# A change to a kernel

A Trainium2 kernel in raw Bass. Each change is traced through the code before it is run; then its result is given, and at the end why.

## The inputs

From the reference program:

~~~python
kernel_name = 'mk_prb_d4_jaxref_r8_775e81'
~~~

The reference program's inputs, by name, type and shape:

~~~text
L0_attn_inputs: float32 [16, 256, 128]
L0_attn_W_in: float32 [128, 512]
L0_attn_K_conv: float32 [4, 1, 256]
L0_attn_b_conv: float32 [256]
L0_attn_W_x: float32 [128, 96]
L0_attn_W_dt: float32 [64, 256]
L0_attn_b_dt: float32 [256]
L0_attn_A_log: float32 [256, 16]
L0_attn_D: float32 [256]
L0_attn_W_out: float32 [256, 128]
L0_attn_b_out: float32 [128]
L0_ffn_norm_weight: float32 [128]
L0_ffn_router_weight: float32 [16, 128]
L0_ffn_router_bias: float32 [16]
L0_ffn_fc1_weight: float32 [12, 512, 128]
L0_ffn_fc1_bias: float32 [12, 512]
L0_ffn_fc2_weight: float32 [12, 128, 512]
L0_ffn_fc2_bias: float32 [12, 128]
L0_ffn_constant_vectors: float32 [2, 128]
L1_attn_Wq: float32 [128, 128]
L1_attn_bq: float32 [128]
L1_attn_Wk: float32 [128, 128]
L1_attn_bk: float32 [128]
L1_attn_Wv: float32 [128, 128]
L1_attn_bv: float32 [128]
L1_attn_Wo: float32 [128, 128]
L1_attn_bo: float32 [128]
L1_ffn_w1: float32 [8, 352, 128]
L1_ffn_w2: float32 [8, 128, 352]
L1_ffn_w3: float32 [8, 352, 128]
L1_ffn_new_w1: float32 [1, 352, 128]
L1_ffn_new_w2: float32 [1, 128, 352]
L1_ffn_new_w3: float32 [1, 352, 128]
L1_ffn_gate_weight: float32 [8, 128]
L1_ffn_new_gate_weight: float32 [1, 128]
L1_ffn_gate_bias: float32 [1]
L2_attn_w_qkv: float32 [128, 384]
L2_attn_b_qkv: float32 [384]
L2_attn_a_q: float32 [8, 16]
L2_attn_b_q: float32 [16, 8]
L2_attn_a_v: float32 [8, 16]
L2_attn_b_v: float32 [16, 8]
L2_attn_w_proj: float32 [128, 128]
L2_attn_b_proj: float32 [128]
L2_ffn_ln_g: float32 [128]
L2_ffn_ln_b: float32 [128]
L2_ffn_attn_w: float32 [128, 128]
L2_ffn_attn_b: float32 [128]
L2_ffn_gate_w: float32 [128, 8]
L2_ffn_w1: float32 [8, 128, 512]
L2_ffn_b1: float32 [8, 512]
L2_ffn_w2: float32 [8, 512, 128]
L2_ffn_b2: float32 [8, 128]
L2_ffn_next_w: float32 [128, 128]
L2_ffn_next_b: float32 [128]
L3_attn_ln_g: float32 [128]
L3_attn_ln_b: float32 [128]
L3_attn_W_in: float32 [128, 640]
L3_attn_b_in: float32 [640]
L3_attn_W_out: float32 [256, 128]
L3_attn_b_out: float32 [128]
L3_attn_gamma_q: float32 [128]
L3_attn_beta_q: float32 [128]
L3_attn_gamma_k: float32 [128]
L3_attn_beta_k: float32 [128]
L3_ffn_wg: float32 [128, 8]
L3_ffn_w1: float32 [8, 128, 512]
L3_ffn_b1: float32 [8, 512]
L3_ffn_w2: float32 [8, 512, 128]
L3_ffn_b2: float32 [8, 128]
~~~

## The kernel

This version passes the check below. Parts that the changes do not touch are left out, as marked.

~~~python
from collections import namedtuple
from contextlib import ExitStack, contextmanager
import concourse.bass as bass
from concourse import mybir
F32 = mybir.dt.float32
BF16 = mybir.dt.bfloat16
I32 = mybir.dt.int32
ALU = mybir.AluOpType
ACT = mybir.ActivationFunctionType
AX_X = mybir.AxisListType.X
P = 128
D = 128
BATCH, T = 16, 256
N = BATCH * T
NT = N // P
QT = T // P
HEADS = 16
# ... lines 18 to 23 left out
DI, DS, DTR, TAPS = 256, 16, 64, 4
# ... lines 25 to 49 left out
def section(nc, title, *names):
    sems = [nc.alloc_semaphore(f"{title}_{n}") for n in names]
    with ExitStack() as ctx:
        def sb(name, shape, dt=F32):
            return ctx.enter_context(nc.sbuf_tensor(f"{title}_{name}", shape, dt))
# ... lines 55 to 59 left out
def setup(nc, g, t, x_in):
    with section(nc, "setup", "filled", "consts") as s, nc.Block() as block:
        @block.sync
        def _(sp):
# ... lines 64 to 68 left out
        def _(pool):
            for b, v in ((g.ident, 0.0), (g.ident_b, 0.0), (g.neg_b, 0.0), (g.ones_b, 1.0), (g.before, 0.0),
                         (g.ones_row, 1.0), (g.zeros, 0.0)):
                nc.gpsimd.memset(b[:], v).then_inc(s.filled, 1)
            nc.gpsimd.memset(g.blank[:], 0.0).then_inc(s.filled, 1)
            nc.gpsimd.memset(g.xn_row[:, :, D:ROW], 0.0).then_inc(s.filled, 1)
            pool.wait_ge(s.filled, 9)
# ... lines 76 to 87 left out
def normalise(nc, g, title, src, dst, dst_t, scale_col=None, bias_col=None, pool_job=None,
# ... lines 89 to 93 left out
    with section(nc, title, "cols_in", "stats_done", "aggr_done", "var_ready", "std_ready", "rstd_step", "xn_ready",
                 "turned", "t_ready", "job_done", "router_in", "router_scaled", "zeroed", "logits_done", "row_in", "r2_step",
                 "r2_sqrt", "xr_ready", "centre_set", "centred", "w_ready", *ROUTE, *MIX) as s:
        W = s.sb("router", [P, max(n_exp, 1)])
# ... lines 98 to 101 left out
        std = s.sb("std", [P, NT])
        rstd = g.rstd
        inv = s.sb("inv", [P, NT])
# ... lines 105 to 113 left out
        job = beside(s, s.sb) if beside else None
# ... lines 115 to 117 left out
        with nc.Block() as block:
            @block.sync
            def _(sp):
# ... lines 121 to 125 left out
                if router is not None:
                    sp.dma_start(W[:], router).then_inc(s.router_in, 16)
# ... lines 128 to 154 left out
            def _(pool):
# ... lines 156 to 160 left out
            def _(dve):
# ... lines 162 to 183 left out
                if router_scale is not None:
                    dve.wait_ge(s.router_in, 32)
                    nc.vector.tensor_scalar(W[:], W[:], wc[:, 0:1], None, ALU.mult).then_inc(s.router_scaled, 1)
# ... lines 187 to 203 left out
            def _(pe):
# ... lines 205 to 249 left out
            def _(act):
                def roots():
                    act.wait_ge(s.var_ready, 1)
                    nc.scalar.activation(std[:], rstd[:], ACT.Sqrt).then_inc(s.std_ready, 1)
# ... lines 254 to 264 left out
                for b in range(NT // G):
                    if raw and b == 2:
                        act.wait_ge(s.centred, 1)
                        nc.scalar.copy(W[:], g.ps[:, LB - 1, 0:n_exp]).then_inc(s.w_ready, 1)
# ... lines 269 to 303 left out
def mamba_front(nc, g, t, u, gate_d, delta, bc_d, r, disp, ybuf, scattered, f):
    SHIFTS = ((1, 0), (0, -1), (2, 1), (3, 2))
    AT_COUNT, AT_SIGMOID = 3, 3
    CH = 512
    NCH = N // CH
    W = 2 * DS
    FROM, BESIDE = 6, 5
    GROUP, LAG = 8, 8
    with section(nc, "front", *ROUTE, "xz_ready", "gate_ready", "gate_out0", "gate_out1", "act_done", "biased",
# ... lines 313 to 324 left out
        with ExitStack() as early:
            job = routing(nc, g, s, lambda name, shape, dt=F32: early.enter_context(
                nc.sbuf_tensor(f"route0_{name}", shape, dt)), t, "route0", E0, 2, CAP0, FIRST_MLP0, r, banks=(4, 5),
# ... lines 328 to 340 left out
        with nc.Block() as block:
            @block.sync
            def _(sp):
# ... lines 344 to 362 left out
                for p in range(2):
                    sp.wait_ge(gate_out[p], BATCH // 2 * 16)
                    sp.wait_ge(bc_out[p], NCH // 2 * 16)
                sp.wait_ge(s.rows_set, 32)
            @block.gpsimd
            def _(pool):
# ... lines 369 to 387 left out
            def _(pe):
# ... lines 389 to 438 left out
            def _(act):
# ... lines 440 to 482 left out
            def _(dve):
                def take(ch):
# ... lines 485 to 489 left out
                    nc.vector.tensor_copy(bc[:, ch % 2], g.ps[0:W, bc_bank(ch), :]).then_inc(s.bc_done, 1)
# ... lines 491 to 536 left out
def mamba_scan(nc, g, t, u, gate_d, delta, bc_d, disp, ybuf, r, scattered, f):
# ... lines 538 to 543 left out
    RING, HELD, AHEAD, HELD_X = 3, 4, 3, 4
    NE, CT = E0 - FIRST_MLP0, CAP0 // P
    W2, B1, B2, WN = FC * P, 2 * FC * P, 2 * FC * P + FC, 2 * FC * P + FC + D
    FIRST, SPACING = NT - SCATTERED_IN_FRONT + 3, 7
# ... lines 548 to 551 left out
    NGRP = NT // GRP
# ... lines 553 to 558 left out
    with section(nc, "scan", *names, "skip_made", "zeroed", "du_ready", "bu_made",
# ... lines 560 to 579 left out
        rows_in, stored = s.sems[:NGRP], (s.stored0, s.stored1)
# ... lines 581 to 600 left out
        with nc.Block() as block:
            @block.sync
            def _(sp):
# ... lines 604 to 626 left out
                def load_tokens(e):
                    if e >= HELD_X:
                        sp.wait_ge(stored[e % 2], ((e - HELD_X) // 2 + 1) * CT * 16)
# ... lines 630 to 644 left out
                for q in range(NQ):
# ... lines 646 to 658 left out
                    if q == Q_LOAD:
                        for p in range(2):
                            sp.wait_ge(stored[p], NE // 2 * CT * 16)
# ... lines 662 to 669 left out
            def _(pool):
# ... lines 671 to 674 left out
                def give_back(e, i):
# ... lines 676 to 678 left out
                    pool.indirect_dma_start(ybuf, bass.IndirectOffsetOnAxis(ap=place, axis=0), eyo[:, e % 2, i, :], None,
                                            bounds_check=ybuf.shape[0] - 1, oob_is_err=False).then_inc(stored[e % 2], 16)
# ... lines 681 to 706 left out
            def _(pe):
# ... lines 708 to 808 left out
            def _(act):
# ... lines 810 to 874 left out
            def _(dve):
# ... lines 876 to 882 left out
                def product(q):
                    dve.wait_ge(s.scan_done, q + 1)
                    dve.wait_ge(c_in[q % HELD], (q // HELD + 1) * 16)
                    if q >= RING:
                        dve.wait_ge(s.sum_done, (q - RING + 1) * DC)
# ... lines 888 to 895 left out
                def take_result(e):
                    dve.wait_ge(s.y_ready, e + 1)
                    if e >= 2:
                        dve.wait_ge(stored[e % 2], e // 2 * CT * 16)
# ... lines 900 to 911 left out
SCATTERED_IN_FRONT = 28
# ... lines 913 to 923 left out
def scatter_choice(nc, pool, done, disp, g, r, n):
    k, i = divmod(n, NT)
    pool.indirect_dma_start(disp, bass.IndirectOffsetOnAxis(ap=r.scat_i[:, k, i:i + 1], axis=0), g.xn_row[:, i, :], None,
                            bounds_check=disp.shape[0] - 1, oob_is_err=False).then_inc(done, 16)
def routing(nc, g, s, sb, t, title, n_exp, top, cap, first, r, banks=(1, 2), scale=None):
# ... lines 929 to 963 left out
    def sync(sp):
        if title == "route1":
            sp.dma_start(bias[:], t["f1_gate_b"].to_broadcast([P, E])).then_inc(s.r_in, 16)
    def tensor(pe):
        pe.wait_ge(s.r_chosen, 1)
        ch = chosen[:].rearrange("p t e -> p (t e)")
        nc.tensor.matmul(g.ps[:, POS, 0:NT * E], g.before[:], ch, start=True, stop=True)
        nc.tensor.matmul(g.ps[:, TOT, 0:NT * E], g.ones_b[:], ch, start=True, stop=True).then_inc(s.r_pos, 1)
# ... lines 972 to 979 left out
    def vector(dve):
        vector_choice(dve)
        vector_place(dve)
# ... lines 983 to 1108 left out
    job = Names()
    job.sync, job.tensor, job.scalar, job.vector, job.gpsimd = sync, tensor, scalar, vector, gpsimd
    job.vector_choice, job.vector_place = vector_choice, vector_place
    return job
def route_and_mix(nc, g, s, sb, t, r, k, in_done, m_out, later_loads):
    job = routing(nc, g, s, sb, t, "route1", E1, 2, None, 0, r, scale=g.rstd[:])
    mix = lora_mix(nc, g, s, sb, k, in_done, m_out)
    def tensor(pe):
        job.tensor(pe)
        mix.tensor(pe)
    def vector(dve):
        job.vector_choice(dve)
        mix.first(dve)
        job.vector_place(dve)
        mix.last(dve)
# ... lines 1124 to 1127 left out
def grouped(nc, g, s, sb, disp, ybuf, r, w13, w2):
# ... lines 1129 to 1137 left out
    stored = (s.stored0, s.stored1)
# ... lines 1139 to 1144 left out
    def sync(sp):
        for j in range(AHEAD1, NJ):
            sp.wait_ge(stored[j % 2], ((j - AHEAD1) // 2 + 1) * 16)
            load_tokens(sp, j)
# ... lines 1149 to 1213 left out
    def vector(dve):
        def take(j):
            if j >= NJ:
                return
            dve.wait_ge(s.turned, j + 1)
            nc.vector.tensor_copy(xt[:, j % 2, :], g.ps[:, 4 * (j % 2), 0:P]).then_inc(s.xt_ready, 1)
        def gated(j):
            if j >= NJ:
                return
            p = j % 2
            dve.wait_ge(s.a_ready, j + 1)
            dve.wait_ge(s.ab_ready, j + 1)
            if j >= 2:
                dve.wait_ge(s.y_ready, j - 1)
            nc.vector.tensor_tensor(rows(h[:, p]), g.ps[:, 4 * p + 2, 0:NH * P], rows(a[:, p]), ALU.mult).then_inc(s.h_ready, 1)
        def give(j):
            if j < 0:
                return
            p = j % 2
            dve.wait_ge(s.y_ready, j + 1)
            if j >= 2:
                dve.wait_ge(stored[p], j // 2 * 16)
            nc.vector.tensor_scalar(yo[:, p, :], g.ps[:, 4 * p + 3, 0:D], xin[:, j % AHEAD1, WEIGHT:WEIGHT + 1], None,
                                    ALU.mult).then_inc(s.y_out, 1)
        take(0)
        take(1)
        gated(0)
        for j in range(NJ):
            give(j - 1)
            take(j + 2)
            gated(j + 1)
        give(NJ - 1)
    def gpsimd(pool):
        nc.gpsimd.memset(wc[:, :, :, H1:H1_WIDE], 0.0).then_inc(s.pads_set, 1)
        for j in range(NJ):
            pool.wait_ge(s.y_out, j + 1)
            pool.indirect_dma_start(ybuf, bass.IndirectOffsetOnAxis(ap=xin[:, j % AHEAD1, ID:ID + 1].bitcast(I32), axis=0),
                                    yo[:, j % 2, :], None, bounds_check=2 * N - 1,
                                    oob_is_err=False).then_inc(stored[j % 2], 16)
        for p in range(2):
            pool.wait_ge(stored[p], len(range(p, NJ, 2)) * 16)
    job = Names()
    job.sync, job.tensor, job.scalar, job.vector, job.gpsimd = sync, tensor, scalar, vector, gpsimd
    job.first_tokens = first_tokens
    return job
def layer1(nc, g, t, m_out):
    with ExitStack() as c:
# ... lines 1261 to 1264 left out
        r.tile_e = c.enter_context(nc.sbuf_tensor("tile_e", [1, TILES1], I32))
# ... lines 1266 to 1269 left out
        m = c.enter_context(section(nc, "moe1", "scattered", "weights_in"))
        r.scattered, r.weights_in = m.scattered, m.weights_in
        w13 = c.enter_context(nc.sbuf_tensor("grouped_w13", [P, E1, 2 * H1], F32))
        w2 = c.enter_context(nc.sbuf_tensor("grouped_w2", [P, E1, len(H1_CUTS) * D], F32))
# ... lines 1274 to 1276 left out
        def prologue(loads, fill):
            with section(nc, "mixes", "mix_in0", "mix_in1") as mixes:
# ... lines 1279 to 1285 left out
                normalise(nc, g, "norm1", g.x, g.xn, g.xn_t, router=t["f1_gate"], n_exp=E1, disp=disp, prefetch=prefetch,
                          pool_job=pool_job, raw=True, table=ACT.Sigmoid,
                          beside=lambda s, sb: route_and_mix(nc, g, s, sb, t, r, k, mixes.sems, m_out, weights))
# ... lines 1289 to 1291 left out
def layer3(nc, g, t, out):
    with ExitStack() as c:
        r = Names()
        r.rows_i = c.enter_context(nc.sbuf_tensor("rows3", [P, 1, NT], I32))
        r.scat_i = c.enter_context(nc.sbuf_tensor("places3", [P, 1, NT], I32))
        r.w = c.enter_context(nc.sbuf_tensor("w3", [P, 1, NT], F32))
        disp = nc.dram_tensor("disp3", (E3 * CAP3, ROW), F32, kind="Internal").ap()
        ybuf = nc.dram_tensor("ybuf3", (N, D), F32, kind="Internal").ap()
        r.r2 = c.enter_context(nc.sbuf_tensor("factor3", [P, NT], F32))
        r.row = None
        gated_and_experts(nc, g, t, out, disp, ybuf, r)
def gated_and_experts(nc, g, t, out, disp, ybuf, r):
# ... lines 1304 to 1309 left out
    FIRST = 31
    HELD = 3
    GRP = 4
    NGRP = NT // GRP
    RESULTS = FIRST + NC + 5
    S_BANK, U_BANK, Z_BANK, V_BANK, O_BANK, TY_BANK, H_BANK = 0, 1, 2, 3, 4, 5, 6
    names = [f"gathered{j}" for j in range(NGRP)]
    with section(nc, "gau", *ROUTE, *names, "w_in", "xs_ready", "turned", "xt_ready",
# ... lines 1318 to 1331 left out
        ex_in, ew_in, stored = (s.ex_in0, s.ex_in1, s.ex_in2), (s.ew_in0, s.ew_in1), (s.stored0, s.stored1)
# ... lines 1333 to 1343 left out
        job = routing(nc, g, s, s.sb, t, "route3", E3, 1, CAP3, 0, r, banks=(H_BANK, TY_BANK), scale=g.rstd[:])
        r2 = r.r2
# ... lines 1346 to 1370 left out
        with nc.Block() as block:
            @block.sync
            def _(sp):
# ... lines 1374 to 1376 left out
                def load_tokens(e):
                    if e >= HELD:
                        for p in range(2):
                            sp.wait_ge(stored[p], landed(p, e - HELD + 1))
# ... lines 1381 to 1390 left out
                for p in range(2):
                    sp.wait_ge(stored[p], landed(p, E3))
# ... lines 1393 to 1404 left out
            def _(pool):
# ... lines 1406 to 1411 left out
                for i in range(NT):
                    pool.indirect_dma_start(disp, bass.IndirectOffsetOnAxis(ap=r.scat_i[:, 0, i:i + 1], axis=0),
                                            g.xn_row[:, i, :], None, bounds_check=disp.shape[0] - 1,
# ... lines 1415 to 1417 left out
                for c in range(NC):
                    lo, n = CUTS[c % 2]
                    pool.wait_ge(s.y_out, c + 1)
                    for i in range(n):
                        place = exin[:, c // 2 % HELD, lo + i, ID:ID + 1].bitcast(I32)
                        pool.indirect_dma_start(ybuf, bass.IndirectOffsetOnAxis(ap=place, axis=0), eyo[:, c % 2, i, :],
                                                None, bounds_check=N - 1, oob_is_err=False).then_inc(stored[c % 2], 16)
            @block.tensor
            def _(pe):
# ... lines 1427 to 1534 left out
                for step in range(STEPS):
                    b, j = divmod(step, 4)
                    c = step - FIRST
# ... lines 1538 to 1554 left out
            def _(act):
                def scaled_rows(b):
# ... lines 1557 to 1560 left out
                    for i in range(QT):
                        tile = b * QT + i
                        ins = nc.scalar.activation(xs[:, b % 4, i, :], g.xn[:, tile, :], ACT.Copy,
                                                   scale=r2[:, tile:tile + 1])
# ... lines 1565 to 1616 left out
                for step in range(STEPS):
                    b, j = divmod(step, 4)
                    c = step - FIRST
# ... lines 1620 to 1630 left out
            def _(dve):
# ... lines 1632 to 1683 left out
                def take_result(c):
# ... lines 1685 to 1688 left out
                    if c >= 2:
                        dve.wait_ge(stored[c % 2], landed(c % 2, c // 2))
# ... lines 1691 to 1703 left out
                for step in range(STEPS):
                    b, j = divmod(step, 4)
                    c = step - FIRST
# ... lines 1707 to 1718 left out
                    for n in combined_at(step):
                        combine(n)
                for n in range(NGRP):
                    if combine_step(n) >= STEPS:
# ... lines 1723 to 1754 stand in the diff
            if ch >= BANKS:
                pe.wait_ge((s.p_low_q, s.p_low_k)[m], ch - BANKS + 1)
            nc.tensor.matmul(bank(ch, m), w[:, m, :], g.xn_t[:, ch * CH:(ch + 1) * CH], start=True,
                             stop=True).then_inc((s.p_yq, s.p_yk)[m], 1)
        def subtract_high(ch):
            if not 0 <= ch < NCH:
                return
            for m, high, left in ((0, s.p_high_q, s.p_rem_q), (1, s.p_high_k, s.p_rem_k)):
                pe.wait_ge(high, ch + 1)
                nc.tensor.matmul(bank(ch, m), g.neg_b[:], parts[:, ch % PB, HIGH[m]], start=False,
                                 stop=True, skip_group_check=True).then_inc(left, 1)
        def subtract_mid(ch):
            if not 0 <= ch < NCH:
                return
            for m, mid, left in ((0, s.p_mid_q, s.p_last_q), (1, s.p_mid_k, s.p_last_k)):
                pe.wait_ge(mid, ch + 1)
                nc.tensor.matmul(bank(ch, m), g.neg_b[:], parts[:, ch % PB, MID[m]], start=False,
                                 stop=True, skip_group_check=True).then_inc(left, 1)
        pe.wait_ge(s.p_w_in, 64)
# ... lines 1774 to 1786 stand in the diff
            dve.wait_ge(ready, ch + 1)
            if part is HIGH and ch >= PB:
                dve.wait_ge(stored[ch % PB], ch // PB * 32)
            nc.vector.tensor_scalar(parts[:, ch % PB, part[0]], bank(ch, 0), b[:, 0:1], None, ALU.add).then_inc(done, 1)
        dve.wait_ge(s.p_w_in, 64)
# ... lines 1792 to 1800 stand in the diff
                return
            act.wait_ge(ready, ch + 1)
            if part is HIGH and ch >= PB:
                act.wait_ge(stored[ch % PB], ch // PB * 32)
            nc.scalar.activation(parts[:, ch % PB, part[1]], bank(ch, 1), ACT.Identity, bias=b[:, 1:2]).then_inc(done, 1)
        act.wait_ge(s.p_w_in, 64)
        for ch in range(NCH + 2):
            take(ch - 2, s.p_last_k, LOW, s.p_low_k)
# ... lines 1809 to 1815 stand in the diff
              ybuf=None, r=None, dense=None):
    PAIRS = HEADS // 2
    NP = BATCH * PAIRS
    NG = HEADS // 4
    LEAD = 12
    RING = 4
    BUFS = 4
    KR, KM = 48, 50
    HR = P // 2
    W = 3 * P if causal else 2 * T
# ... lines 1826 to 1828 left out
    O_BANK = 6
    FILLS = BUFS + 3
    MID = (6 if moe else 4) * PAIRS
    GRP = 4
# ... lines 1833 to 1839 stand in the diff
                  "y_ready", "y_out", "stored0", "stored1", "combined"]
    if dense:
        names += ["fc_in", "fw_in0", "fw_in1", "f_r2", "f_sqrt", "f_xs", "f_turned", "f_x2", "f_att", "f_xa", "f_up", "f_act",
                  "f_y", "f_yt", "f_z", "f_zb", "f_zg", "f_added"]
    with section(nc, title, *names, *PROJECT, "w_in", "filled", "ones_set", "consts", "biased", "qk_in0", "qk_in1", "qk_in2", "qk_in3",
# ... lines 1845 to 1851 left out
        qs = s.sb("qs", [P, BUFS, PAIRS, T], BF16)
        ks = s.sb("ks", [P, BUFS, PAIRS, T], BF16)
        vx = s.sb("vx", [P, 2, QT, HEADS, P // 4])
        mb = s.sb("mb", [P, 2, PAIRS, 2 * (3 if causal else 2)])
# ... lines 1856 to 1860 left out
        mx_in = (s.mx_in0, s.mx_in1)
        gathered = s.sems[:NGRP]
        p_w = s.sb("p_w", [P, 2, D])
        p_b = s.sb("p_b", [P, 2])
        def weights(sp):
            for i in range(2):
                sp.dma_start(p_w[:, i, :], project[2 * i]).then_inc(s.p_w_in, 16)
                sp.dma_start(p_b[:, i:i + 1], project[2 * i + 1]).then_inc(s.p_w_in, 16)
            for dst, src in ((bo_s, bo), (wv_s, wv), (wo_s, wo), (bv_s, bv)):
                sp.dma_start(dst[:], src).then_inc(s.w_in, 16)
        def load_half(sp, b, half):
            tok, p, at = slice(b * T, (b + 1) * T), b % BUFS, half * HR
            for row, n in ((0, 3), (3, 2), (5, 1)):
                sp.dma_start(qs[at + row * HD:at + (row + n) * HD, p], q_parts[
# ... lines 1875 to 1883 stand in the diff
            nc.gpsimd.memset(mb[:], 0.0).then_inc(s.filled, 1)
            for p in range(2):
                nc.gpsimd.memset(vx[:, p], 0.0).then_inc(s.filled, 1)
# ... lines 1887 to 1901 left out
                        n_consts += 3
                pool.wait_ge(s.consts, n_consts)
            pool.wait_ge(s.filled, FILLS)
# ... lines 1905 to 1921 stand in the diff
            job = moe(s, s.sb)
        if dense:
            job = dense(s, s.sb)
        def m_slot(i):
            return 3 if i < BESIDE else (2 * (i - LEAD) + 1) % 3
        def s_slot(i):
            return 2 * i % 3
        steps = range(-LEAD, NP + PAIRS)
        def top(eng, b):
            eng.wait_ge(s.mt_ready, b + 1)
            for half in range(2):
                eng.dma_start(qs[half * HR + KR:half * HR + KM, b % BUFS],
                              mt[half * 2 * PAIRS:(half + 1) * 2 * PAIRS, b % 2, :]).then_inc(mx_in[b % 2], 16)
        with nc.Block() as block:
            @block.sync
            def _(sp):
                def load(b):
                    if b % 2 == 0:
# ... lines 1940 to 1951 stand in the diff
                        job.first_tokens(sp)
                    if b + BUFS < BATCH:
                        sp.wait_ge(s.s_ready, (b + 1) * PAIRS)
                        load(b + BUFS)
                    if (moe or dense) and (b + 1) * PAIRS == MID:
                        job.sync(sp)
            @block.gpsimd
            def _(pool):
# ... lines 1960 to 1984 left out
                if dense:
                    pool.wait_ge(s.w_in, 64)
                    pool.wait_ge(s.p_low_q, NCH)
                    for i in range(0, NT, 2):
                        nc.gpsimd.tensor_tensor(g.x[:, i:i + 2, :], g.x[:, i:i + 2, :],
                                                bo_s[:, None, :].to_broadcast([P, 2, D]), ALU.add).then_inc(s.biased, 2)
                    job.gpsimd(pool)
                if moe:
                    for n in range(2 * NT):
                        i, (k, tile) = n // 2, divmod(n, NT)
                        if n % 2 == 0:
                            if 1 <= i < NCH:
                                pool.wait_ge(s.p_low_q, i)
                            elif NCH <= i < NCH + LEAD // 3:
                                pool.wait_ge(s.m_taken, 3 * (i - NCH + 1))
                            elif i >= NCH + LEAD // 3:
                                pool.wait_ge(s.p_ready, 2 * (i - NCH - LEAD // 3) + 1)
                        if tile == 0:
                            mark(k)
                        if n == 2 * NCH:
                            pool.wait_ge(s.w_in, 64)
                        pool.indirect_dma_start(disp, bass.IndirectOffsetOnAxis(ap=r.scat_i[:, k, tile:tile + 1], axis=0),
                                                g.xn_row[:, tile, :], None, bounds_check=disp.shape[0] - 1,
                                                oob_is_err=False).then_inc(r.scattered, 16)
                        if 2 * NCH <= n < 2 * NCH + NT:
                            add_bias(n - 2 * NCH)
# ... lines 2011 to 2021 left out
            def _(pe):
                def maximum(i):
                    b, j = divmod(i, PAIRS)
                    p, step = b % BUFS, i - LEAD
                    if j == 0:
                        pe.wait_ge(qk_in[p], (b // BUFS + 1) * LOADS)
                    if step >= 1:
                        pe.wait_ge(s.p_ready, step)
                    elif 1 <= i < BESIDE:
                        pe.wait_ge(s.m_taken, i)
                    elif i >= 3 + BESIDE:
                        pe.wait_ge(s.m_taken, i - 2)
                    for q in range(QT):
                        lo, hi = ((0, P), (P, 3 * P))[q] if causal else (q * T, (q + 1) * T)
                        for half in range(2):
                            rows_of = slice(half * HR, half * HR + KR)
                            ins = nc.tensor.matmul(g.ps[:, 2 * m_slot(i) + half, lo:hi],
                                                   qs[rows_of, p, j, q * P:(q + 1) * P], ks[rows_of, p, j, 0:hi - lo],
                                                   start=True, stop=not causal)
                        if causal:
                            for h in range(2):
                                for half in range(2):
                                    rows_of = slice(half * HR, (half + 1) * HR)
                                    ins = nc.tensor.matmul(g.ps[:, 2 * m_slot(i) + half, hi - P + h * HR:hi],
                                                           half_eye[rows_of, h, :], ahead_k[rows_of, h, h * HR:P],
                                                           start=False, stop=h == 1)
                    ins.then_inc(s.m_ready, 1)
                def scores(i):
                    b, j = divmod(i, PAIRS)
                    p = b % BUFS
                    if j == 0:
                        pe.wait_ge(mx_in[b % 2], (b // 2 + 1) * 32)
                    if i + LEAD - 2 < NP:
                        pe.wait_ge(s.m_taken, i + LEAD - 1)
# ... lines 2056 to 2073 left out
                def values(gi, k):
                    b, jg = divmod(gi, NG)
# ... lines 2076 to 2082 left out
                    for r in range(4):
                        i, half = 2 * gi + r // 2, r % 2
                        ins = nc.tensor.matmul(g.ps[r * 32:(r + 1) * 32, O_BANK, q0:T],
                                               vx[:, b % 2, k, 4 * jg + r, :],
                                               pr[:, i % RING, half, k * T:k * T + T - q0],
# ... lines 2088 to 2090 left out
                def turn_outputs(b, q):
                    pe.wait_ge(s.o_taken, (b + 1) * NG)
# ... lines 2093 to 2098 left out
                    for gi in range(NG):
                        ins = nc.tensor.transpose(g.ps[:, MISC, gi * P:(gi + 1) * P],
                                                  ot[:, b % 2, gi, q * P:(q + 1) * P], g.ident[:])
                    ins.then_inc(s.ot_turned, 1)
                def turn_back(b):
                    pe.wait_ge(s.n_done, 2 * b + 2)
                    for q in range(QT):
                        ins = nc.tensor.transpose(g.ps[:, MISC, q * P:(q + 1) * P], on[:, q, :], g.ident[:])
                    ins.then_inc(s.back_turned, 1)
                def turn_maximum(b):
                    pe.wait_ge(s.nm_ready, b + 1)
                    if b >= 2:
                        pe.wait_ge(s.back_done, b - 1)
                    elif b == 1:
                        pe.wait_ge(s.vx_ready, 1)
                    for q in range(QT):
                        ins = nc.tensor.matmul(g.ps[0:4 * PAIRS, MISC, q * P:(q + 1) * P],
                                               m2[:, q].rearrange("p g a j -> p (g a j)"), g.ident_b[:],
                                               start=True, stop=True)
                    ins.then_inc(s.turned_nm, 1)
# ... lines 2119 to 2125 left out
                def project_out(b):
                    pe.wait_ge(s.back_done, b + 1)
                    pe.wait_ge(s.vx_ready, min(b + 3, BATCH))
                    for q in range(QT):
                        ins = nc.tensor.matmul(g.ps[:, MISC, q * D:(q + 1) * D], on_t[:, q * P:(q + 1) * P], wo_s[:],
                                               start=True, stop=True)
# ... lines 2132 to 2138 stand in the diff
                        pe.wait_ge(s.m_taken, MID + LEAD)
                        pe.wait_ge(s.p_ready, MID)
                        pe.wait_ge(s.o_taken, MID // 2 - 1)
                        pe.wait_ge(s.out_done, MID // PAIRS - 1)
# ... lines 2143 to 2150 stand in the diff
                        values(step // 2 - 1, step % 2)
                    if b >= 1 and j in (OT0, OT1):
                        turn_outputs(b - 1, j - OT0)
                    if b >= 1 and j == BACK:
                        turn_back(b - 1)
                    if 1 <= b + 1 < BATCH and j == TURN:
                        turn_maximum(b + 1)
# ... lines 2158 to 2162 left out
            def _(act):
                if dense:
                    job.root(act)
                parts.scalar(act)
                nc.scalar.preload_act_table(ACT.Exp)
                def exponent(i):
                    act.wait_ge(s.s_ready, i + 1)
                    if i >= RING:
                        act.wait_ge(s.pv_done, i // 2 - 1)
                    at = 2 * s_slot(i)
                    nc.scalar.activation(pr[:, i % RING], g.ps[:, at:at + 2, 0:W], ACT.Exp,
                                         scale=scale).then_inc(s.p_ready, 1)
                def take_outputs(gi):
                    act.wait_ge(s.pv_done, gi + 1)
                    nc.scalar.copy(ot[:, gi // NG % 2, gi % NG, :], g.ps[:, O_BANK, 0:T]).then_inc(s.o_taken, 1)
                for step in steps:
                    b, j = divmod(step, PAIRS)
                    if 4 <= step <= NP + 2 and step % 2 == 0:
                        take_outputs(step // 2 - 2)
# ... lines 2182 to 2187 stand in the diff
                        act.wait_ge(s.back_turned, b)
                        nc.scalar.copy(on_t[:], g.ps[:, MISC, 0:T]).then_inc(s.back_done, 1)
                    if 0 <= b + 1 < BATCH and j == TURN:
                        act.wait_ge(s.turned_nm, b + 2)
                        if b >= 1:
                            act.wait_ge(mx_in[(b + 1) % 2], (b - 1) // 2 * 32 + 32)
# ... lines 2194 to 2200 stand in the diff
                if dense:
                    job.variance(dve)
                dve.wait_ge(s.w_in, 64)
                def reduce(i):
                    b, j = divmod(i, PAIRS)
                    dve.wait_ge(s.m_ready, i + 1)
                    at = 2 * m_slot(i)
                    if causal:
                        v.tensor_reduce(mb[:, b % 2, j, :].rearrange("p (g n) -> p g n", g=2),
                                        g.ps[:, at:at + 2, 0:W].rearrange("p g (n k) -> p g n k", k=P),
                                        AX_X, ALU.max).then_inc(s.m_taken, 1)
                    else:
                        v.tensor_reduce(mb[:, b % 2, j, :],
                                        g.ps[:, at:at + 2, :].rearrange("p g (n k) -> p (g n) k", k=T),
                                        AX_X, ALU.max).then_inc(s.m_taken, 1)
                def split_maximum(b):
                    c = Chain(dve, s.m_step, b * (3 if causal else 1))
                    dve.wait_ge(s.m_taken, (b + 1) * PAIRS)
                    if b >= 1:
                        dve.wait_ge(s.turned_nm, b)
                    found = mb[:, b % 2].rearrange("p j (g n) -> p j g n", g=2)
                    if causal:
                        c.add(v.tensor_copy(m[:, :, :, 0], found[:, :, :, 0]))
                        c.step(v.tensor_tensor(m[:, :, :, 1], found[:, :, :, 1], found[:, :, :, 2], ALU.max))
                        found = m[:]
                    c.step(v.tensor_copy(m2[:, :, :, 0, :], found.rearrange("p j g n -> p n g j")))
                    v.tensor_tensor(m2[:, :, :, 1, :], found.rearrange("p j g n -> p n g j"), m2[:, :, :, 0, :],
                                    ALU.subtract).then_inc(s.nm_ready, 1)
                def normal(b, q):
                    dve.wait_ge(s.ot_turned, 2 * b + q + 1)
                    if b >= 1:
                        dve.wait_ge(s.back_turned, b)
                    o = g.ps[:, MISC, :].rearrange("p (h i) -> p h i", i=P // 4)
                    v.reciprocal(rc[:, q, :], o[:, :, HD]).then_inc(s.r_step, 1)
# ... lines 2235 to 2241 stand in the diff
                        job.factor(dve)
                    if (moe or dense) and step == MID:
                        dve.wait_ge(s.out_done, MID // PAIRS - 1)
                        job.vector(dve)
                    if BESIDE <= step + LEAD < NP:
                        reduce(step + LEAD)
                        if (step + LEAD) % PAIRS == PAIRS - 1:
                            split_maximum((step + LEAD) // PAIRS)
                    if b >= 1 and j in (OT0, OT1):
                        normal(b - 1, j - OT0)
                    if 0 <= b + 1 < BATCH and j == VALUES:
                        dve.wait_ge(s.v_ready, b + 2)
                        v.tensor_tensor(vx[:, (b + 1) % 2, :, :, 0:HD],
                                        g.ps[:, MISC, 0:QT * D].rearrange("p (k h d) -> p k h d", k=QT, h=HEADS),
                                        bv_s[:, None, :].to_broadcast([P, QT, D]).rearrange(
                                            "p k (h d) -> p k h d", h=HEADS), ALU.add).then_inc(s.vx_ready, 1)
                    if b >= 1 and j == OUT:
# ... lines 2259 to 2262 left out
                        if dense and step >= MID:
# ... lines 2264 to 2295 left out
    def tensor(pe):
        for i in range(2):
            pe.wait_ge(s.m_mixed, i + 1)
            nc.tensor.matmul(g.ps[:, weights[i], 0:P], w[:, i, :], mix[:, i, :], start=True, stop=True)
            if i == 0:
                ins = nc.tensor.matmul(g.ps[:, B_BANK, 0:1], mix[:, 0, :], bi[:, 0:1], start=True, stop=True)
            else:
                ins = nc.tensor.matmul(g.ps[:, B_BANK, P:2 * P], bi[:, 1:2].to_broadcast([P, P]), mix[:, 1, :],
                                       start=True, stop=True)
            ins.then_inc(s.m_both, 1)
# ... lines 2306 to 2317 left out
    job = Names()
    job.products, job.tensor, job.first, job.last = product, tensor, first, last
    return job
def attn2(nc, g, t, m):
    qp = nc.dram_tensor("q2_parts", (3, D, N), BF16, kind="Internal").ap()
    kp = nc.dram_tensor("k2_parts", (3, D, N), BF16, kind="Internal").ap()
    def prologue(loads, fill):
        normalise(nc, g, "norm2", g.x, g.xn, g.xn_t, prefetch=loads, pool_job=lambda pool, rows_done: fill(pool))
    attention(nc, g, "att2", prologue, (m.wq[:], m.bq[:], t["a2_wk"], t["a2_bk"]), m.wv[:], m.bv[:], t["a2_wo"],
              t["a2_bo"].to_broadcast([P, D]), qp, kp, False, HD ** -0.5,
              dense=lambda s, sb: dense_experts(nc, g, s, sb, t))
def dense_experts(nc, g, s, sb, t):
    MB, RUN = 2, N // 2 // E2
    C = MB * RUN
    CT = C // P
    W2, B1, B2, WN = FC * P, 2 * FC * P, 2 * FC * P + FC, 2 * FC * P + FC + 1
    H_BANK, A_BANK, Y_BANK, T_BANK, Z_BANK = 0, 4, 5, 6, 7
    w = sb("fw", [P, 2, WN])
    ht = sb("ht", [P, FC, C])
    aw = sb("aw", [P, D])
    nw = sb("nw", [P, D])
    ab = sb("ab", [P, 1])
    nb = sb("nb", [P, D])
    ln_g = sb("ln_g", [P, 1])
    ln_b = sb("ln_b", [P, 1])
    var = sb("var", [P, NT])
    std = sb("std", [P, NT])
    inv = sb("inv", [P, NT])
    r2 = sb("r2", [P, NT])
    xs = sb("xs", [P, E2, CT, D])
    x2 = sb("x2_t", [P, 2, C])
    xa = sb("xa", [P, 2, C])
    yt = sb("yt", [P, C])
    zb = sb("zb", [P, C])
    z = sb("z", [P, C])
# ... lines 2353 to 2365 left out
    def sync(sp):
        for e in range(2, E2):
            sp.wait_ge(s.f_yt, e - 1)
            load_weights(sp, e)
    def root(act):
        act.wait_ge(s.f_r2, 3)
        nc.scalar.activation(std[:], var[:], ACT.Sqrt).then_inc(s.f_sqrt, 1)
    def variance(dve):
        second_variance(nc, g, dve, s.f_r2, var)
    def factor(dve):
        second_root(nc, dve, s.f_r2, s.f_sqrt, var, std, inv, r2)
    def gpsimd(pool):
        pool.wait_ge(s.f_r2, 8)
        for e in range(E2):
            for i, tile in enumerate(tiles(e)):
                ins = nc.gpsimd.tensor_scalar(xs[:, e, i, :], g.xn[:, tile, :], r2[:, tile:tile + 1], None, ALU.mult)
# ... lines 2382 to 2473 left out
    def vector(dve):
        v = nc.vector
        def residual(e):
            if e >= E2:
                return
            dve.wait_ge(s.f_att, e + 1)
            if e >= 2:
                dve.wait_ge(s.f_up, (e - 1) * FC)
            v.scalar_tensor_tensor(out=xa[:, e % 2].rearrange("p (m t) -> p m t", m=MB),
                                   in0=g.ps[:, A_BANK, :].rearrange("p (m t) -> p m t", m=MB), scalar=ab[:, 0:1],
                                   in1=run_of(g.xn_t[:], e), op0=ALU.add, op1=ALU.add).then_inc(s.f_xa, 1)
        def result(e):
            dve.wait_ge(s.f_y, e + 1)
            if e >= 1:
                dve.wait_ge(s.f_z, e)
            v.tensor_scalar(yt[:], g.ps[:, Y_BANK, :], w[:, e % 2, B2:B2 + 1], None, ALU.add).then_inc(s.f_yt, 1)
        def following(e):
            if e < 0:
                return
            dve.wait_ge(s.f_z, e + 1)
            if e >= 1:
                dve.wait_ge(s.f_zg, e)
            v.tensor_tensor(zb[:].rearrange("p (k d) -> p k d", d=D),
                            g.ps[:, Z_BANK, :].rearrange("p (k d) -> p k d", d=D),
                            nb[:, None, :].to_broadcast([P, CT, D]), ALU.add).then_inc(s.f_zb, 1)
        def add(e):
            if e < 0:
                return
            dve.wait_ge(s.f_zg, e + 1)
            xs_e = g.x[:].rearrange("p (m t) d -> p m t d", m=MB)[:, :, 2 * e:2 * e + 2, :]
            v.tensor_tensor(xs_e, xs_e, z[:].rearrange("p (m t d) -> p m t d", m=MB, d=D),
                            ALU.add).then_inc(s.f_added, 1)
        residual(0)
        for e in range(E2):
            residual(e + 1)
            following(e - 1)
            result(e)
            add(e - 1)
        following(E2 - 1)
        add(E2 - 1)
    job = Names()
    job.weights, job.sync, job.gpsimd, job.tensor, job.scalar, job.vector = weights, sync, gpsimd, tensor, scalar, vector
    job.root, job.variance, job.factor = root, variance, factor
    return job
def layer0(nc, g, t, x_in):
    with ExitStack() as l:
# ... lines 2520 to 2524 left out
        m = l.enter_context(section(nc, "moe0", "scattered", "taps_in", "taps_scaled", "scan_in", "bias_in"))
        u = l.enter_context(nc.sbuf_tensor("u", [P, DC, N], F32))
        delta = l.enter_context(nc.sbuf_tensor("delta", [P, DC, N], F32))
        r = Names()
        r.const_w = l.enter_context(nc.sbuf_tensor("const_w0", [P, 2, NT], F32))
        r.scat_i = l.enter_context(nc.sbuf_tensor("places0", [P, 2, NT], I32))
        r.w = l.enter_context(nc.sbuf_tensor("w0", [P, 2, NT], F32))
        r.r2 = l.enter_context(nc.sbuf_tensor("factor0", [P, NT], F32))
        r.row = t["f0_norm"].to_broadcast([P, D])
        r.bias = l.enter_context(nc.sbuf_tensor("router_bias0", [P, E0], F32))
# ... lines 2535 to 2537 left out
        f.a_neg = l.enter_context(nc.sbuf_tensor("a_neg", [P, DC, DS], F32))
        f.d_col = l.enter_context(nc.sbuf_tensor("d_col", [P, DC], F32))
        f.near_last = l.enter_context(nc.sbuf_tensor("near_last", [P, NT - ADDED_IN_FRONT, D], F32))
        f.w_out = l.enter_context(nc.sbuf_tensor("w_out_m", [P, DC, D], F32))
        with ExitStack() as c:
            f.bc = c.enter_context(nc.sbuf_tensor("b_conv", [P, DC], F32))
            f.w = c.enter_context(nc.sbuf_tensor("w_in_sb", [P, 2 * DI], F32))
            f.wk = c.enter_context(nc.sbuf_tensor("w_taps", [P, TAPS, DI], F32))
# ... lines 2546 to 2560 left out
def program(nc, t, out):
    with ExitStack() as ctx:
        def sb(name, shape, dt=F32):
            return ctx.enter_context(nc.sbuf_tensor(name, shape, dt))
        g = Names()
        g.ps = ctx.enter_context(nc.psum_tensor("banks", [P, 8, 512], F32))
# ... lines 2567 to 2574 left out
        g.before = sb("before", [P, P], BF16)
# ... lines 2576 to 2582 left out
        with section(nc, "load", "x_in0", "x_in1", "x_in2", "x_in3") as s:
# ... lines 2584 to 2588 left out
def layouts(i):
# ... lines 2590 to 2607 left out
    def pack(w1, b1, w2, b2):
        w1, b1, w2, b2 = (np.asarray(a) for a in (w1, b1, w2, b2))
        e, _, f = w1.shape
# ... lines 2611 to 2627 left out
    by_d = np.arange(D).reshape(HEADS // 2, 2, HD).transpose(2, 1, 0).ravel()
# ... lines 2629 to 2639 left out
    for m, order in (("q", by_d), ("v", np.arange(D))):
        a, b = np.asarray(i["L2_attn_a_" + m]), np.asarray(i["L2_attn_b_" + m])
        rank = a.shape[1]
        big_a = np.zeros((HEADS, rank, HEADS, HD), a.dtype)
        big_b = np.zeros((HEADS, rank, HEADS, HD), b.dtype)
        for h in range(HEADS):
# ... lines 2646 to 2666 left out
def kernel(**inputs):
# ... lines 2668 to 2672 left out
    t = {name: nc.dram_tensor(name, a.shape, mybir.dt.from_np(a.dtype), kind="ExternalInput").ap()
# ... lines 2674 to 2678 left out
~~~

## The check

Each version is built for the chip and then run in the instruction-level simulator with its race detector on. The run must end, and the outputs must be finite and agree with the reference within bounds. A version can fail by a data race, a semaphore race, a deadlock, NaN or inf, wrong values, a read of memory that it has not written, or a refusal by the build. The simulator fills memory that was never written with NaN and refuses most reads of bytes that still belong to an earlier tile.

## Change 1, to the kernel above

~~~diff
--- before.py
+++ after.py
@@ -1723,32 +1723,27 @@
                         combine(n)
 PROJECT = ("p_w_in", "p_yq", "p_yk", "p_high_q", "p_high_k", "p_rem_q", "p_rem_k", "p_mid_q", "p_mid_k", "p_last_q",
            "p_last_k", "p_low_q", "p_low_k", "p_stored0", "p_stored1", "p_stored2",
-           "p_stored3")
-def projections(nc, g, s, sb, w, b, q_parts, k_parts, early_load):
+           "p_stored3", "p_stored4", "p_stored5", "p_stored6")
+def projections(nc, g, s, sb, w, b, q_parts, k_parts):
     CH = 512
     NCH = N // CH
-    EARLY, PB, BANKS = 1, 4, 3
+    PB, BANKS, FIRST = 7, 3, 6
     parts = sb("p_parts", [P, PB, 6, CH], BF16)
-    stored = (s.p_stored0, s.p_stored1, s.p_stored2, s.p_stored3)
+    stored = (s.p_stored0, s.p_stored1, s.p_stored2, s.p_stored3, s.p_stored4, s.p_stored5, s.p_stored6)
     HIGH, MID, LOW = (0, 5), (1, 4), (2, 3)
     def bank(ch, m):
         return g.ps[:, 2 * (ch % BANKS) + m, :]
-    def sync(sp):
-        for ch in range(NCH):
-            for m, out, low in ((0, q_parts, s.p_low_q), (1, k_parts, s.p_low_k)):
-                sp.wait_ge(low, ch + 1)
-                sp.dma_start(out[:, :, ch * CH:(ch + 1) * CH].rearrange("a r t -> r a t"),
-                             parts[:, ch % PB, 3 * m:3 * m + 3]).then_inc(stored[ch % PB], 16)
-            if ch == EARLY:
-                sp.wait_ge(stored[0], 32)
-            if EARLY <= ch < EARLY + 4:
-                early_load(sp, (ch - EARLY) // 2, (ch - EARLY) % 2)
+    def store(sp, ch):
+        for m, out, low in ((0, q_parts, s.p_low_q), (1, k_parts, s.p_low_k)):
+            sp.wait_ge(low, ch + 1)
+            sp.dma_start(out[:, :, ch * CH:(ch + 1) * CH].rearrange("a r t -> r a t"),
+                         parts[:, ch % PB, 3 * m:3 * m + 3]).then_inc(stored[ch % PB], 16)
     def chunk_stored(eng, ch):
         eng.wait_ge(stored[ch % PB], (ch // PB + 1) * 32)
     def all_stored(eng):
         for ch in range(NCH - PB, NCH):
             chunk_stored(eng, ch)
-    def tensor(pe, beside):
+    def tensor(pe, maximum, turn_maximum):
         def product(ch, m):
             if not 0 <= ch < NCH:
                 return
@@ -1774,13 +1769,16 @@
         for ch in range(NCH + 2):
             product(ch, 0)
             subtract_mid(ch - 2)
+            if ch >= FIRST:
+                maximum(2 * (ch - FIRST))
             product(ch, 1)
             subtract_high(ch - 1)
-            if ch >= NCH - 1:
-                beside(ch - NCH + 1)
+            if ch >= FIRST:
+                maximum(2 * (ch - FIRST) + 1)
+        turn_maximum(0)
         pe.wait_ge(s.p_low_q, NCH)
         pe.wait_ge(s.p_low_k, NCH)
-    def vector(dve, beside):
+    def vector(dve, reduce, split_maximum):
         def take(ch, ready, part, done):
             if not 0 <= ch < NCH:
                 return
@@ -1792,9 +1790,12 @@
         for ch in range(NCH + 2):
             take(ch, s.p_yq, HIGH, s.p_high_q)
             take(ch - 2, s.p_last_q, LOW, s.p_low_q)
+            if ch >= FIRST:
+                reduce(2 * (ch - FIRST))
             take(ch - 1, s.p_rem_q, MID, s.p_mid_q)
-            if ch >= NCH - 1:
-                beside(ch - NCH + 1)
+            if ch >= FIRST:
+                reduce(2 * (ch - FIRST) + 1)
+        split_maximum(0)
     def scalar(act):
         def take(ch, ready, part, done):
             if not 0 <= ch < NCH:
@@ -1809,7 +1810,7 @@
             take(ch, s.p_yk, HIGH, s.p_high_k)
             take(ch - 1, s.p_rem_k, MID, s.p_mid_k)
     job = Names()
-    job.sync, job.tensor, job.vector, job.scalar = sync, tensor, vector, scalar
+    job.store, job.tensor, job.vector, job.scalar = store, tensor, vector, scalar
     job.chunk_stored, job.all_stored = chunk_stored, all_stored
     return job
 def attention(nc, g, title, prologue, project, wv, bv, wo, bo, q_parts, k_parts, causal, scale, moe=None, disp=None,
@@ -1833,7 +1834,7 @@
     NGRP = NT // GRP
     FIRST_GRP = MID // PAIRS // 2
     NCH = N // 512
-    BESIDE = 3
+    BESIDE = 8
     names = [f"gathered{j}" for j in range(NGRP)]
     if moe:
         names += [f"x_in{j}" for j in range(AHEAD1)] + ["marked", "paired", "turned", "xt_ready", "ab_ready", "a_ready", "h_ready", "up_half", "w_copied", "pads_set",
@@ -1875,9 +1876,6 @@
                     0:n, :, tok].rearrange("a (d g j) t -> g (a d) j t", g=2, j=PAIRS)[half]).then_inc(qk_in[p], 16)
                 sp.dma_start(ks[at + row * HD:at + (row + n) * HD, p], k_parts[
                     3 - n:3, :, tok].rearrange("a (d g j) t -> g (a d) j t", g=2, j=PAIRS)[half]).then_inc(qk_in[p], 16)
-        def early_load(sp, b, half):
-            sp.wait_ge(s.filled, FILLS)
-            load_half(sp, b, half)
         def fill(pool):
             for p in range(BUFS):
                 nc.gpsimd.memset(ks[:, p], -1.0).then_inc(s.filled, 1)
@@ -1905,17 +1903,17 @@
             nc.gpsimd.memset(vx[:, :, :, :, HD:HD + 1], 1.0).then_inc(s.ones_set, 1)
             pool.wait_ge(s.ones_set, 1)
         prologue(weights, fill)
+        pr = s.sb("pr", [P, RING, 2, W])
+        ot = s.sb("ot", [P, 2, NG, T])
+        rc = s.sb("rc", [P, 2, HEADS])
+        on = s.sb("on", [P, QT, D])
+        on_t = s.sb("on_t", [P, T])
         m = s.sb("m", [P, PAIRS, 2, QT])
         m2 = s.sb("m2", [P, QT, 2, 2, PAIRS], BF16)
         mt = s.sb("mt", [4 * PAIRS, 2, T], BF16)
         with ExitStack() as early:
             parts = projections(nc, g, s, lambda name, shape, dt=F32: early.enter_context(
-                nc.sbuf_tensor(f"{title}_{name}", shape, dt)), p_w, p_b, q_parts, k_parts, early_load)
-        pr = s.sb("pr", [P, RING, 2, W])
-        ot = s.sb("ot", [P, 2, NG, T])
-        rc = s.sb("rc", [P, 2, HEADS])
-        on = s.sb("on", [P, QT, D])
-        on_t = s.sb("on_t", [P, T])
+                nc.sbuf_tensor(f"{title}_{name}", shape, dt)), p_w, p_b, q_parts, k_parts)
         if moe:
             gb = s.sb("gb", [P, NT, D])
             result_rows = (g.xn, gb)
@@ -1940,12 +1938,19 @@
                         parts.chunk_stored(sp, b // 2)
                     for half in range(2):
                         load_half(sp, b, half)
-                parts.sync(sp)
+                sp.wait_ge(s.filled, FILLS)
+                parts.store(sp, 0)
+                load(0)
+                load(1)
+                for ch in range(1, 4):
+                    parts.store(sp, ch)
                 load(2)
+                sp.wait_ge(mx_in[0], 32)
+                for ch in range(4, NCH):
+                    parts.store(sp, ch)
+                load(3)
                 for b in range(BATCH - 1):
                     top(sp, b + 1)
-                    if b == 0:
-                        load(3)
                     if b == 2 and dense:
                         job.weights(sp)
                     if moe and (b + 1) * PAIRS == MID:
@@ -2132,7 +2137,7 @@
                     ins.then_inc(s.out_ready, 1)
                 if causal:
                     pe.wait_ge(s.consts, 15)
-                parts.tensor(pe, maximum)
+                parts.tensor(pe, maximum, turn_maximum)
                 for step in steps:
                     b, j = divmod(step, PAIRS)
                     if (moe or dense) and step == MID:
@@ -2143,8 +2148,6 @@
                         job.tensor(pe)
                     if 0 <= step < NP:
                         scores(step)
-                    if step + LEAD == PAIRS:
-                        turn_maximum(0)
                     if BESIDE <= step + LEAD < NP:
                         maximum(step + LEAD)
                     if 2 <= step <= NP + 1:
@@ -2182,6 +2185,8 @@
                     if (moe or dense) and step == MID:
                         job.scalar(act)
                         nc.scalar.preload_act_table(ACT.Exp)
+                    if step == PAIRS:
+                        parts.all_stored(act)
                     if 0 <= step < NP:
                         exponent(step)
                     if b >= 1 and j == BACK:
@@ -2194,7 +2199,6 @@
                         nc.scalar.copy(mt[:, (b + 1) % 2, :], g.ps[0:4 * PAIRS, MISC, 0:T]).then_inc(s.mt_ready, 1)
                         if b == -1:
                             top(act, 0)
-                            parts.all_stored(act)
             @block.vector
             def _(dve):
                 v = nc.vector
@@ -2235,7 +2239,7 @@
                     dve.wait_ge(s.r_step, 2 * b + q + 1)
                     v.tensor_tensor(on[:, q, :].rearrange("p (h d) -> p h d", d=HD), o[:, :, 0:HD],
                                     rc[:, q, :, None].to_broadcast([P, HEADS, HD]), ALU.mult).then_inc(s.n_done, 1)
-                parts.vector(dve, reduce)
+                parts.vector(dve, reduce, split_maximum)
                 for step in steps:
                     b, j = divmod(step, PAIRS)
                     if dense and step == 0:
~~~

### Trace

1. Hunks in order.
 - `PROJECT` gains `p_stored4` to `p_stored6`.
 - `projections`: PB goes 4→7, so `p_parts` grows and buffer reuse changes. `sync` becomes `store`.
 - `tensor` and `vector` run `maximum`/`reduce` 0..7 from ch 6 on, then `turn_maximum(0)`/`split_maximum(0)`.
 - BESIDE goes 3→8, so `m_slot` is 3 (banks 6, 7) for i<8.
 - `early_load` goes.
 - `pr`, `ot`, `rc`, `on`, `on_t` are now allocated before the `early` block that holds `p_parts`.
 - The sync queue is reordered, with a wait on `mx_in[0]`.
 - The PE step loop loses `turn_maximum(0)`.
 - ACT's `all_stored` moves from the b=-1 turn to `step == PAIRS`.

2. Buffers in `projections`. NCH = 4096/512 = 8 and PB = 7. Only chunk 7 reuses a buffer, slot 0, with `stored[0] >= 7//7*32 = 32`. `store(0)` supplies 32 before `load(0)`. `chunk_stored(7)` asks `stored[0] >= 64`. `all_stored` covers chunks 1..7, thus slots 1..6 at 32 and slot 0 at 64. The counts agree. The second increment pair on `stored[0]` needs `p_low_q` and `p_low_k >= 8`, which follow the waits at 32 on DVE and ACT. No semaphore race there.

3. Can the sync queue deadlock? SP does store 0, loads 0 and 1, stores 1..3, load 2, then waits `mx_in[0] >= 32`. That needs `top(act, 0)`, hence `mt_ready` 1, hence PE's `turn_maximum(0)` after its whole chunk loop. The loop needs the filled buffers of chunks 0..7, and only chunk 7 needs a store, that of chunk 0, already made. PE's `maximum(0)` needs `load(0)`, also before the wait. No cycle. `load(3)` has no chunk wait of its own (3 is odd), but `load(2)` already waited on chunk 1, tokens 512..1023, which covers it.

4. Fill ordering: `sp.wait_ge(s.filled, FILLS)` with 4+1+2 = 7 replaces the wait in `early_load`. It stands before both loads. Closed.

5. PSUM. Chunks use banks 0..5. Maxima 0..7 use banks 6 and 7, each waiting `m_taken >= i`. `turn_maximum(0)` waits `nm_ready >= 1`, and `split_maximum(0)` waits `m_taken >= 8`, so the bank of maximum 7 is read out first. Maxima 8, 9, 10 take slots (-7)%3=2, (-5)%3=1, 0. PE first waits `p_low_q` and `p_low_k >= 8`. Maximum 11 takes slot 2 and waits `m_taken >= 9`. Maximum 12 takes slot 1 and waits 10. `scores(0)` in slot 0 waits 11. Each count names the earlier user of its slot.

6. SBUF overlay. `p_parts` is released at the end of `early`, so later allocations lie on its addresses. Before: 4*6*512*2 = 24576 B. After it, in the dense call (W=512), `pr` 4*2*512*4 = 16384 and `ot` 2*4*256*4 = 8192 covered exactly those 24576 B. Then `rc`, `on`, `on_t` added 2176 B, so the job's tensors began beyond it. Now those five stand below, and `p_parts` is 7*6*512*2 = 43008 B. The next thing laid on it in attention 2 is the first tensor of `dense(s, s.sb)`.

7. Which dense tensors fall inside 43008 B? `xs_e` slices 2e:2e+2 of 16, so E2 = 8, RUN = 256, C = 512, CT = 4. H_BANK 0 up to A_BANK 4 points to FC = 4. Offsets without padding: `fw` 2*1029*4 = 8232, `ht` 8192 to 16424, `aw` and `nw` to 17448, `ab` 4, `nb` 512, `ln_g`/`ln_b` 8 to 17972. `var` is 17972..18100, `std` to 18228, `inv` to 18356, `r2` to 18484, `xs` 16384 B to 34868. Small padding does not move these out. A slot of `p_parts` is 6144 B. Thus `var` and `std` lie in slot 2, part 5 (17408..18432), `inv` and `r2` around the slot 2/3 edge, and `xs` over slots 3, 4 and 5.

8. When are they used? `job.root(act)` stands before `parts.scalar(act)`, and on DVE `job.variance(dve)` stands before `parts.vector(...)`. So `var` and `std` are written first, and then ACT's `take(2, ..., HIGH, ...)` writes `parts[:, 2, 5]` over them. At `if dense and step == 0`, `job.factor(dve)` is handed `var`, `std`, `inv`, `r2`. Its body is left out, but `std` is the square root it must use, and it now holds bf16 parts of k. That alone would spoil values.

9. Is there also an unordered access? `factor` writes `inv` and `r2` at DVE step 0. The DMA of `store(2)` reads `parts[:, 2, 3:6]`, and `store(3)` reads slot 3. Who waits for `stored[2]` and `stored[3]` before that? SP waits on chunks 0 and 1 only for loads 0 to 2. `load(4)` comes after `s_ready >= 8`, and ACT's `all_stored` is at step 8. DVE up to step 0 waits for `m_ready`, which depends on loads 0 and 1. The Trainium skill says that DMAs through the same engine or queue are not ordered in completion, so those loads do not vouch for store 2. Nothing orders DVE's write after that read.

10. The pool makes it wider. The Pool waits `p_low_q >= NCH` and, in `job.gpsimd`, `f_r2 >= 8`, then writes `xs` for all experts, over slots 3 to 5. Stores 4 and 5 are issued only after `mx_in[0] >= 32`, and their completion is not waited for by the pool or by what it waits on. Another unordered write against a DMA read. The old position of `all_stored` on ACT guarded `pr`, which no longer lies there.

11. Do `fw` loads collide? `job.weights(sp)` follows `top(sp, 3)`, `mt_ready >= 4`, after ACT's step 8 with `all_stored`. That one closes. In the moe call the first tensor on the area is `gb` (16384 B); its gather and the bodies of `mark` and `add_bias` are left out, so nothing is claimed there.

12. Ranking. The waits and banks of the new pipeline hold. The fault is in placement: the dense job's early tensors now share bytes with live `p_parts`. The detector should meet the unordered write of `inv`/`r2`, or of `xs`, against the store DMAs while running, before any output comparison could show the corrupted `std`. A numerical failure stands second. The forecast is a data race.

Verdict before the run: it fails with a data race (chance of passing: 4 in 100).

### Result

The version failed with a data race.

~~~text
RaceCondition: Single-core race (core 0)
WRITE(att2_inv) without proper synchronization with prior op READ(att2_p_parts) that updates att2_p_stored2 to 32, but this WRITE only waited on att2_p_stored2 >= 0 since its last clear or decrement (56 increments before that are not counted). The prior op is SDMA packets on HWDGE queue of SP (qSPDynamicHW) engines 0,1,2,3,4,5,6,7,8,9,10,11,12,13,14,15 (#721 on engine 0).
Prior Instruction I-18568 :  SP DMACopy wait:S[att2_p_low_k]>=3 out=[dt.bfloat16@k2_parts_set+1024:[[4096, 128], [524288, 3], [1, 512]]] in=[dt.bfloat16@att2_p_parts_set+7680:[[21504, 128], [512, 3], [1, 512]]] queue=qSPDynamicHW mode=Copy oob_is_err=True cce_op=AluOpType.bypass single_packet=False ant_dge_precooked=True  update:S[att2_p_stored2]+=16
Current Instruction I-22514 : DVE Reciprocal wait:S[att2_f_sqrt]>=1 out=[dt.float32@att2_inv_set:[[32, 128], [1, 32]]] in=[dt.float32@att2_std_set:[[32, 128], [1, 32]]]  update:S[att2_f_r2]++1
~~~

## Trying a fix

Steps 7 to 10 found it: `att2_inv` shares slot 2 with `store(2)`, whose `att2_p_stored2` DVE never awaited. `var`, `std`, `inv`, `r2` are put on bytes beyond `p_parts`, since step 8 shows waits alone would leave `std` spoiled; before the Pool's `xs` the patch puts `parts.all_stored(pool)`.

~~~diff
--- before.py
+++ after.py
@@ -1994,4 +1994,5 @@
                         nc.gpsimd.tensor_tensor(g.x[:, i:i + 2, :], g.x[:, i:i + 2, :],
                                                 bo_s[:, None, :].to_broadcast([P, 2, D]), ALU.add).then_inc(s.biased, 2)
+                    parts.all_stored(pool)
                     job.gpsimd(pool)
                 if moe:
@@ -2345,8 +2346,4 @@
     ln_g = sb("ln_g", [P, 1])
     ln_b = sb("ln_b", [P, 1])
-    var = sb("var", [P, NT])
-    std = sb("std", [P, NT])
-    inv = sb("inv", [P, NT])
-    r2 = sb("r2", [P, NT])
     xs = sb("xs", [P, E2, CT, D])
     x2 = sb("x2_t", [P, 2, C])
@@ -2355,4 +2352,8 @@
     zb = sb("zb", [P, C])
     z = sb("z", [P, C])
+    var = sb("var", [P, NT])
+    std = sb("std", [P, NT])
+    inv = sb("inv", [P, NT])
+    r2 = sb("r2", [P, NT])
     w_in = (s.fw_in0, s.fw_in1)
     def tiles(e):
~~~

The large dense tensors take 8232 + 8192 + 1548 + 16384 + 4096 + 4096 + 6144 = 48692 B, so the four small ones start past the 43008 B of `p_parts`; the total is unchanged. The Pool waits for 32 on slots 1 to 6 and 64 on slot 0, and none of those stores depends on `xs`, so no cycle arises. The risk left is an overlay in an omitted body, chiefly the moe call, where printed Pool waits on `p_ready` look sufficient. Chance of passing: 85 in 100.

The patched version passed the check.

The run confirms that the placement and the Pool wait together are enough; the patched version was not run on a chip. The patch cures the fault and keeps the change's pipeline. The Pool's wait is wider than it needs to be: `xs` waits for all stores, although at its new place it meets slots 2 to 5 alone. No run tested the move or the Pool wait alone. The printed code shows no further place to mend; for the moe call, whose bodies are partly left out, only the passed check speaks.

## Why change 1 failed

The DMA page of the Trainium skill gives the deciding rule: the full count of a DMA's completion semaphore shows that it is done with its bytes. Within one ring a later packet's write also comes after an earlier packet's read, but that does not help here: loads 0 and 1, the ones that DVE's waits before `factor` cover, are issued before `store(2)`.

In the older kernel `pr` and `ot` took the released area, guarded by ACT's `all_stored`, and the dense tensors lay beyond.

A chip would be harmed too: by ACT's program order and the waits between the engines (not run), `std` is overwritten before DVE reads it. Whether the reported DMA would still be reading depends on timing.

The trace in hindsight. Steps 7 and 9 decided it, and they hold: the overlap of `inv` with slot 2 from the one and the pair of accesses from the other are what the message reports. In step 9 it is the order of issue, not the lack of order within a queue, that keeps loads 0 and 1 from vouching for the read of store 2. Step 8 rested on the left-out body of `second_root`; the message settles the part that matters by showing the Reciprocal reading `std`.

Step 7 inferred FC = 4 from the bank numbers, and the reported overlap agrees with it.

Step 10's second fault, `xs` against the stores, was never reported by a run. The patched version closes it with `parts.all_stored(pool)`, and removes the overwritten `std` of step 8 by declaring the four small tensors last.

To carry over. When a change reorders or grows scoped SBUF allocations, lay out in bytes what now reuses the released area. For each new tenant's first writer, on every engine, find what orders it after the old tensor's last accesses there, DMA reads included, and check that no tenant is live while the old tensor is being written.
